# A change to a kernel

A Trainium2 kernel in raw Bass. Each change is traced through the code before it is run; then its result is given, and at the end why.

## The inputs

The reference program's inputs, by name, type and shape:

~~~text
x: float32 [8, 100, 512]
ctx_1024: float32 [8, 722, 512]
mask_BxS2_bk0: bool [8, 722]
L0_ffn_gate: float32 [512, 16]
L0_ffn_W1: float32 [16, 512, 1024]
L0_ffn_b1: float32 [16, 1024]
L0_ffn_W2: float32 [16, 1024, 512]
L0_ffn_b2: float32 [16, 512]
L1_xattn_ln_x_g: float32 [512]
L1_xattn_ln_x_b: float32 [512]
L1_xattn_ln_l_g: float32 [512]
L1_xattn_ln_l_b: float32 [512]
L1_xattn_q_gamma: float32 [64]
L1_xattn_k_gamma: float32 [64]
L1_xattn_W_q: float32 [512, 512]
L1_xattn_W_kv: float32 [512, 1024]
L1_xattn_W_out: float32 [512, 512]
L1_xattn_b_out: float32 [512]
L1_ffn_Wg: float32 [4, 512]
L1_ffn_bg: float32 [4]
L1_ffn_Wi: float32 [2048, 512]
L1_ffn_Wo: float32 [512, 2048]
L1_ffn_A: float32 [4, 4, 512]
L1_ffn_B: float32 [4, 2048, 4]
~~~

## The kernel

This version passes the check below. Parts that the changes do not touch are left out, as marked.

~~~python
import numpy as np
import concourse.bass as bass
from concourse import mybir
from contextlib import ExitStack
FP32 = mybir.dt.float32
BF16 = mybir.dt.bfloat16
I32 = mybir.dt.int32
U32 = mybir.dt.uint32
ALU = mybir.AluOpType
ACT = mybir.ActivationFunctionType
AX = mybir.AxisListType.X
B, S, D = 8, 100, 512
C = 722
P = 128
KD = D // P
CT = -(-C // P)
# ... lines 17 to 23 stand in the diff
E_N, H = 16, 1024
HJ = H // P
TOPK = 3
SLOT_TILES = B * S * TOPK // P + E_N
XT = B * S
KC = P
NK = KC + S
NG = 3
NTB = SLOT_TILES + NG
BIG = 1e30
EPS = 1e-5
def allocator(nc, ctx):
# ... lines 36 to 40 left out
    def sb(name, shape, dt=FP32):
        return ctx.enter_context(nc.sbuf_tensor(name, shape, dt))
    def pb(name, shape):
        n = 1
        for m in shape[1:]:
            n *= m
        bank = ctx.enter_context(nc.psum_tensor(name, [P, 512], FP32))[0:shape[0], 0:n]
        return bank if len(shape) == 2 else bank.rearrange("p (a b) -> p a b", b=shape[2])
    def sem(name):
        used.append(nc.alloc_semaphore(name))
        return used[-1]
    return sb, pb, sem
def make_linker(eng, sem):
    def link(ins):
        sem[1] += 1
        ins.then_inc(sem[0], 1)
        eng.wait_ge(sem[0], sem[1])
    return link
def distances(nc, io, res):
    ctx = ExitStack()
    with ctx:
        sb, pb, sem = allocator(nc, ctx)
# ... lines 63 to 66 left out
        mv = sb("mv_a", [S, B, 2])
# ... lines 68 to 77 left out
        ds = sb("ds", [P, 2, CT, ST])
        tp = [pb(f"tpa{i}", [P, KD, P]) for i in range(2)]
        pbb = [pb(f"pbb{i}", [P, 512]) for i in range(2)]
        pd = [[pb(f"pd{i}", [P, 512]) for i in range(2)], [t[:, :, :].rearrange("p k s -> p (k s)") for t in tp]]
        pa = [pb(f"pa{i}", [P, CT]) for i in range(2)]
# ... lines 83 to 85 left out
        st_ok, var_ok, rs_ok, xl_ok = sem("st_ok"), sem("var_ok"), sem("rs_ok"), sem("xl_ok")
        tp_ok, xt_ok, xq_ok, bb_mm, bb_ok = sem("tp_ok"), sem("xt_ok"), sem("xq_ok"), sem("bb_mm"), sem("bb_ok")
        aa_ok, pd_ok, d2_ok, ds_ok = sem("aa_ok"), sem("pd_ok"), sem("d2_ok"), sem("ds_ok")
# ... lines 89 to 94 stand in the diff
        flag, one8, runs, pos = sb("flag", [P, B]), sb("one8", [P, B]), sb("runs", [P, B]), res["pos"]
        prk, ptk = pbb[1][:, 400:400 + CT * B], pbb[1][:, 400 + CT * B:400 + 2 * CT * B]
        m0, m_in, lower0, tri_ok, kept_ok, rk_ok = (sem(n) for n in ("m0", "m_in", "lower0", "tri_ok", "kept_ok", "rk_ok"))
        block = ctx.enter_context(nc.Block())
        def keep_ranks(dve, link):
# ... lines 100 to 107 left out
            link(dve.scalar_tensor_tensor(pos[:, :, :], pos[:, :, :], 1.0, kept[:, :, :], ALU.add, ALU.mult))
            link(dve.tensor_scalar(pos[:, :, :], pos[:, :, :], -1.0, None, ALU.add))
            link(dve.tensor_scalar(flag[:, :], off[:, CT, :], float(KC), None, ALU.is_gt))
            link(dve.tensor_tensor_scan(runs[:, :], one8[:, :], flag[:, :], 0.0, ALU.mult, ALU.add))
            dve.tensor_copy(res["flag"][:, 0:B], flag[:, :])
            dve.tensor_scalar(res["flag"][:, B:B + 1], runs[:, B - 1:B], 1.0, None, ALU.is_ge)
            link(dve.tensor_copy(res["runs"][:, 1:B + 1], runs[:, :]))
        def store(act, b):
# ... lines 116 to 130 stand in the diff
            for b in range(B):
                if b >= NCT:
# ... lines 133 to 137 left out
            for b in range(B - NCT - 1, B):
                load_cost(sp, b)
# ... lines 140 to 145 stand in the diff
            pool.affine_select(out=ident[:, :], in_=ident[:, :], compare_op=ALU.not_equal, fill=1.0, base=0,
                               pattern=[[-1, P]], channel_multiplier=1).then_inc(id1, 1)
            pool.memset(lower[:, :], 1.0).then_inc(lower0, 1)
            pool.memset(onesb[:, :], 1.0).then_inc(tri_ok, 1)
            pool.wait_ge(lower0, 1)
            pool.affine_select(out=lower[:, :], in_=lower[:, :], compare_op=ALU.is_gt, fill=0.0, base=0,
                               pattern=[[1, P]], channel_multiplier=-1).then_inc(tri_ok, 1)
            pool.wait_ge(m_in, 16 * CT)
            pool.tensor_copy(kept[:, :, :], mask8[:, :, :]).then_inc(kept_ok, 1)
            pool.memset(ds[:, :, :, 0:PAD], BIG).then_inc(pads_set, 1)
        @block.vector
        def _(dve):
            link = make_linker(dve, res["dve_chain"])
            dve.memset(d2[:, :, :, :], 0.0).then_inc(zf, 1)
            for g in range(B // 2):
# ... lines 161 to 163 left out
                dve.tensor_scalar(rstd[:, bs], mv[:, bs, 1], EPS, None, ALU.add).then_inc(var_ok, 1)
                dve.wait_ge(st_ok, g + 1)
                link(dve.reciprocal(rstd[:, bs], rstd[:, bs]))
                for b in (2 * g, 2 * g + 1):
                    dve.tensor_scalar(xl[:, b, :], x_sb[:, b, :], mv[:, b, 0:1], rstd[:, b:b + 1],
                                      ALU.subtract, ALU.mult).then_inc(xl_ok, 1)
# ... lines 170 to 177 left out
            def squares(b):
                dve.wait_ge(aa_mm, b + 1)
                dve.tensor_copy(aa[:, b * CT:b * CT + CT - 1], pa[b % 2][:, 0:CT - 1])
                dve.tensor_copy(aa[0:CR[-1], b * CT + CT - 1:b * CT + CT], pa[b % 2][0:CR[-1], CT - 1:CT]).then_inc(aa_ok, 1)
# ... lines 182 to 205 left out
        def roots(act, b):
            act.wait_ge(rs_ok, b + 1)
            if b >= 2:
                act.wait_ge(ds_out[b % 2], 32 * (b // 2))
            if b == 0:
                act.wait_ge(pads_set, 1)
            act.activation(ds[:, b % 2, :, PAD:ST], d2[:, b % 2, :, :], ACT.Sqrt).then_inc(ds_ok, 1)
            store(act, b)
        @block.scalar
        def _(act):
            def keep_T(b):
                act.wait_ge(tp_ok, b + 1)
                act.activation(xlT[:, :, b * S:(b + 1) * S], tp[b % 2][:, :, 0:S], ACT.Copy, scale=-2.0).then_inc(xt_ok, 1)
# ... lines 219 to 226 left out
            for n in range(B + 3):
                if n < B:
# ... lines 229 to 231 left out
                    act.activation(cq[n % 2][:, :, :], cT[n % NCT][:, :, :], ACT.Square).then_inc(cq_ok, 1)
                if n == 0:
                    for g in range(2):
                        act.wait_ge(xt_ok, 4 * g + 4)
                        act.activation(xlq[:, :, g * 400:(g + 1) * 400], xlT[:, :, g * 400:(g + 1) * 400], ACT.Square,
                                       scale=0.5).then_inc(xq_ok, 1)
# ... lines 238 to 240 left out
        def _(pe):
# ... lines 242 to 274 left out
            pe.matmul(prk[:, :], lower[:, :], kept[:, :, :].rearrange("p t b -> p (t b)"), start=True, stop=True).then_inc(rk_ok, 1)
# ... lines 276 to 283 left out
                products(n)
def warp(nc, io, res):
# ... lines 286 to 327 stand in the diff
            pool.iota(where[:, :, 0], pattern=[[0, CT]], base=0, channel_multiplier=1,
                      allow_small_or_imprecise_dtypes=True).then_inc(cs, 1)
            pool.iota(where[:, :, 1], pattern=[[1, CT]], base=0, channel_multiplier=0,
                      allow_small_or_imprecise_dtypes=True).then_inc(cs, 1)
            pool.memset(onesw[:, :], 1.0).then_inc(cs, 1)
            pool.iota(base[:, :], pattern=[[C, B]], base=0, channel_multiplier=0,
                      allow_small_or_imprecise_dtypes=True).then_inc(cs, 1)
            pool.wait_ge(cs, 5)
        def select(pool, b):
            if b >= 2:
                pool.wait_ge(idx_mm, b - 1)
            for t in range(CT):
                ins = pool.tensor_scalar(sel[b % 2][:, t, :], slots_row[:, :], pos[:, t, b:b + 1], None, ALU.is_equal)
            ins.then_inc(sel_ok, 1)
# ... lines 342 to 350 left out
        def read_index(act, b):
            act.wait_ge(idx_mm, b + 1)
            act.copy(idxf[:, b:b + 1], pidx[b % 2][:, 0:1])
            act.copy(t128[:, b:b + 1], pidx[b % 2][:, 1:2])
            act.copy(fill[:, b, :], pfil[b % 2][0:S, :]).then_inc(idx_rd, 1)
        def finish_index(pool):
            pool.wait_ge(idx_rd, B)
            pool.tensor_scalar(t128[:, :], t128[:, :], float(P), None, ALU.mult).then_inc(idx_step, 1)
            pool.wait_ge(idx_step, 1)
            pool.tensor_tensor(idxf[:, :], idxf[:, :], t128[:, :], ALU.add).then_inc(idx_step, 1)
            pool.wait_ge(idx_step, 2)
# ... lines 362 to 501 stand in the diff
    link(ins)
    for i in range(n):
        ins = dve.bn_aggr(mv[:, i, :], stats[:, i, :])
    link(ins)
def route(nc, io, res):
    ctx = ExitStack()
    with ctx:
# ... lines 509 to 518 stand in the diff
        prob = sb("prob", [S, B, E_N])
        lmax, lsum = sb("lmax", [S, B]), sb("lsum", [S, B])
# ... lines 521 to 527 left out
        before = sb("before", [S, S])
        tot = sb("tot", [S, B, E_N])
        off = sb("off", [S, B + 1, E_N])
        ntile, tiles_to, one_e = sb("ntile", [S, E_N]), sb("tiles_to", [S, E_N]), sb("one_e", [S, E_N])
        slot = sb("slot", [S, B, E_N])
# ... lines 533 to 539 stand in the diff
        tile0, slot0, token = sb("tile0", [S, NT + 1]), sb("slot0", [S, P]), sb("token", [S, TOPK, B])
        tnum, within, dump = sb("tnum", [S, KB]), sb("within", [S, KB]), sb("dump", [P, 2])
        where_to = sb("where_to", [P, NT])
        ptab = pb("ptab", [P, 3 * NT])
        over_ok, tile_ok, of_ok, in_ok, tab_mm, idx_ok, kept_rows = (sem(n) for n in (
            "over_ok", "tile_ok", "of_ok", "in_ok", "tab_mm", "idx_ok", "kept_rows"))
        px = [pb(f"px{i}", [S, D]) for i in range(2)]
        pt = [pb(f"pt{i}", [P, KD, P]) for i in range(2)]
# ... lines 548 to 554 stand in the diff
        block = ctx.enter_context(nc.Block())
# ... lines 556 to 565 stand in the diff
                sp.wait_ge(xn_ok, b + 1)
                sp.dma_start(res["sum_d"][b * S:(b + 1) * S, :], x_sb[:, b, :]).then_inc(kept_rows, 16)
                sp.dma_start(res["xn_d"][b * S:(b + 1) * S, :], xn[:, b, :]).then_inc(kept_rows, 16)
            sp.wait_ge(kept_rows, 32 * B)
        @block.gpsimd
        def _(pool):
            pool.iota(iota_e[:, :], pattern=[[1, E_N]], base=0, channel_multiplier=0,
# ... lines 573 to 575 left out
            pool.affine_select(out=before[:, :], in_=before[:, :], compare_op=ALU.is_gt, fill=0.0, base=0,
                               pattern=[[1, S]], channel_multiplier=-1).then_inc(cs_ok, 1)
# ... lines 578 to 590 left out
            pool.tensor_tensor(of_tile[:, :, 0, :], over[:, :, 0:NT], over[:, :, 1:NT + 1], ALU.subtract).then_inc(tile_ok, 1)
            pool.wait_ge(tile_ok, 1)
            pool.tensor_tensor(of_tile[:, :, 1, :], of_tile[:, :, 0, :],
                               token[:, :, :].rearrange("p k b -> p (k b)").unsqueeze(2).broadcast_to([S, KB, NT]), ALU.mult).then_inc(of_ok, 1)
            pool.tensor_tensor(of_tile[:, :, 2, :], of_tile[:, :, 0, :],
                               res["gates"][:, :, :].rearrange("p k b -> p (k b)").unsqueeze(2).broadcast_to([S, KB, NT]), ALU.mult).then_inc(of_ok, 1)
            pool.wait_ge(idx_ok, 1)
            pool.wait_ge(kept_rows, 32 * B)
            for i in range(NG):
                pool.indirect_dma_start(out=res["xg_sb"][:, i, :], out_offset=None, in_=res["xn_d"],
                                        in_offset=bass.IndirectOffsetOnAxis(ap=res["gidx"][:, i:i + 1], axis=0)).then_inc(res["xg_in"][i], 16)
        @block.tensor
        def _(pe):
# ... lines 604 to 618 left out
            def logits(b):
                if b == 0:
                    pe.wait_ge(gate_in, 16)
# ... lines 622 to 650 left out
        def _(dve):
            link = make_linker(dve, res["dve_chain"])
            dve.memset(one_e[:, :], 1.0)
            def widen(b):
                n, m = b * CT, b % NPF * CT
                dve.wait_ge(path_in[b], 32)
                if b >= NPF:
                    dve.wait_ge(px_ok, b - NPF + 1)
                dve.tensor_copy(pathf[:, m:m + CT - 1, :], pathb[:, n:n + CT - 1, :])
                dve.tensor_copy(pathf[0:CR[-1], m + CT - 1, :], pathb[0:CR[-1], n + CT - 1, :]).then_inc(pathf_ok, 1)
# ... lines 661 to 667 left out
            for b in range(B):
# ... lines 669 to 675 left out
                dve.tensor_scalar(rstd[:, b:b + 1], mv[:, b, 1:2], EPS, None, ALU.add).then_inc(var_ok, 1)
                dve.wait_ge(st_ok, b + 1)
                link(dve.reciprocal(rstd[:, b:b + 1], rstd[:, b:b + 1]))
                dve.tensor_scalar(xn[:, b, :], x_sb[:, b, :], mv[:, b, 0:1], rstd[:, b:b + 1], ALU.subtract, ALU.mult).then_inc(xn_ok, 1)
# ... lines 680 to 741 left out
INNER, HEADS, DH = 512, 8, 64
NKD = C + S
def experts(nc, io, res):
    ctx = ExitStack()
    with ctx:
        sb, pb, sem = allocator(nc, ctx)
# ... lines 748 to 754 left out
        stats, mv = sb("stats_e", [S, 2, B, 6]), sb("mv_e", [S, 2, B, 2])
# ... lines 756 to 762 left out
        ph = [bank[:, 0:P] for bank in banks]
        py = pb("py", [P, D])
# ... lines 765 to 781 left out
        def _(sp):
            def bias(e, u):
# ... lines 784 to 844 left out
        def _(act):
# ... lines 846 to 850 left out
            with act.Fori(0, E_N - 1, 2) as e:
                for u in range(2):
                    t0, t1 = tiles_of(act, e + u)
                    with act.Fori(t0, t1) as w:
                        for j in range(HJ):
                            act.wait_ge(h_mm, 8 * w + j + 1)
                            act.activation(hT[:, j, :], ph[j % NH][:, :], ACT.Relu,
                                           bias=b1[:, bass.ds((e + u) * HJ + j, 1)]).then_inc(relu_ok, 1)
# ... lines 859 to 878 left out
            dve.tensor_scalar(kb[:, :, 0:KC], res["fill"][:, :, :], -BIG, BIG, ALU.mult, ALU.add)
# ... lines 880 to 951 left out
def attend(nc, io, res):
    ctx = ExitStack()
    with ctx:
        sb, pb, sem = allocator(nc, ctx)
        ident, rows, lat = res["ident"], res["rows_k"], res["lat"]
# ... lines 957 to 974 left out
        least = [sb(f"least{u}", [S, HEADS]) for u in range(2)]
# ... lines 976 to 995 left out
        LAT = KC
# ... lines 997 to 1004 left out
        def product(pe, n, idx):
            c0, c1 = (LAT, NK) if idx in (0, 1, 3) else (0, KC)
# ... lines 1007 to 1020 left out
        def scores(pe, b, u, h):
            pe.wait_ge(least_ok, 8 * b + h + 1)
            lo = DH * (h % 2)
# ... lines 1024 to 1124 left out
        def _(act):
# ... lines 1126 to 1135 left out
            def prepare(n, u, i):
                first = isinstance(n, int) and n == 0
                if i == 1:
                    act.wait_ge(t_mm, 6 * n + 2)
                    for k in range(KD):
                        ins = act.activation(lnT[:, k, LAT:NK], bt[:, k * P:k * P + S], ACT.Identity,
                                             scale=vec[:, 2, k:k + 1], bias=vec[:, 3, k:k + 1])
# ... lines 1143 to 1280 left out
def attend_full(nc, io, res):
# ... lines 1282 to 1287 left out
    with ctx:
        sb, pb, sem = allocator(nc, ctx)
# ... lines 1290 to 1292 left out
        stats, mv, rstd = sb("stats_d", [P, CT, 6]), sb("mv_d", [P, CT, 2]), sb("rstd_d", [P, CT])
        spare = [res["tiles"][:, B + i * NT:B + (i + 1) * NT, :] for i in range(3)]
        rows = spare[0]
# ... lines 1296 to 1300 left out
        bias = sb("bias_d", [S, NKD])
# ... lines 1302 to 1304 left out
        low, least, total, rtot = sb("low_d", [S, 2]), sb("least_d", [S, 1]), sb("total_d", [S, HEADS]), sb("rtot_d", [S, HEADS])
# ... lines 1306 to 1329 left out
        def _(pe):
            def body(b, r):
# ... lines 1332 to 1336 left out
                def turned(dst, src, rr):
# ... lines 1338 to 1357 left out
                for h in range(HEADS):
                    lo, c, hd = DH * (h % 2), h // 2, slice(h * DH, (h + 1) * DH)
# ... lines 1360 to 1398 left out
        def _(dve):
# ... lines 1400 to 1403 left out
            def body(b, r):
# ... lines 1405 to 1474 left out
                for h in range(HEADS):
                    take()
                    for i, bank in enumerate((b0, b1)):
                        dve.tensor_tensor_reduce(out=sc[:, i * HALF:(i + 1) * HALF], in0=bank[0:S, 0:HALF], in1=bias[:, i * HALF:(i + 1) * HALF],
                                                 scale=1.0, scalar=3e38, op0=ALU.add, op1=ALU.min, accum_out=low[:, i:i + 1])
# ... lines 1480 to 1507 left out
def feed_forward(nc, io, res):
    ctx = ExitStack()
    with ctx:
        sb, pb, sem = allocator(nc, ctx)
        x_sb, ident, ones = res["x"], res["ident"], res["ones"]
        Wi, WoT = res["Wmem"][:, :].rearrange("p (k f) -> p k f", f=F), sb("WoT", [P, FJ, D])
# ... lines 1514 to 1516 left out
        stats, mv, rstd = sb("stats_f", [S, B, 6]), sb("mv_f", [S, B, 2]), sb("rstd_f", [S, B])
        xn = sb("xn_f", [S, B, D])
# ... lines 1519 to 1538 left out
        turned = [bx] * 4 + bank + [bx]
# ... lines 1540 to 1592 left out
        def _(pe):
# ... lines 1594 to 1633 left out
            def base(i):
# ... lines 1635 to 1644 left out
            def down(i):
# ... lines 1646 to 1679 left out
        def _(dve):
            link = make_linker(dve, res["dve_chain"])
            for g in range(0, B, 2):
# ... lines 1683 to 1687 left out
                dve.tensor_scalar(rstd[:, g:g + 2], mv[:, g:g + 2, 1], EPS, None, ALU.add).then_inc(var_ok, 1)
                dve.wait_ge(root_ok, g // 2 + 1)
                link(dve.reciprocal(rstd[:, g:g + 2], rstd[:, g:g + 2]))
                for b in two:
                    dve.tensor_scalar(xn[:, b, :], x_sb[:, b, :], mv[:, b, 0:1], rstd[:, b:b + 1], ALU.subtract, ALU.mult).then_inc(xn_ok, 1)
# ... lines 1693 to 1699 left out
            dve.tensor_tensor(sc4, sc4, lmax[:, :].unsqueeze(2).broadcast_to([S, B, E_L]), ALU.subtract).then_inc(sub_ok, 1)
# ... lines 1701 to 1728 left out
            for i in range(4):
# ... lines 1730 to 1732 left out
                dve.tensor_tensor(wdiag[i % 2][:, :, :], ident[0:S, 0:S].unsqueeze(1).broadcast_to([S, B // 2, S]),
                                  top[:, g * B // 2:(g + 1) * B // 2, k:k + 1].broadcast_to([S, B // 2, S]), ALU.mult).then_inc(rep_ok, 1)
# ... lines 1735 to 1738 left out
            def weigh(i, k):
# ... lines 1740 to 1743 left out
                dve.scalar_tensor_tensor((h1, h2)[k][i % 2][:, :], bank[i % NBK][:, 0:NT4], 0.0, wb[k][:, g * NT4:(g + 1) * NT4],
                                         ALU.max, ALU.mult).then_inc((read1, read2)[k], 1)
# ... lines 1746 to 1749 left out
            def finish(b):
                dve.wait_ge(back_mm, b + 1)
                dve.tensor_tensor(x_sb[:, b, :], x_sb[:, b, :], turned[b][0:S, :], ALU.add).then_inc(acc_rd, 1)
# ... lines 1753 to 1765 left out
def build(nc, io, scratch):
    ctx = ExitStack()
    with ctx:
        sb, pb, sem = allocator(nc, ctx)
        res = dict(scratch)
# ... lines 1771 to 1776 left out
        res["fill"] = sb("fill", [S, B, KC], BF16)
        res["xg_sb"] = sb("xg_sb", [P, NG, D])
        res["Wmem"] = sb("Wmem", [P, 2 * KD * H])
        res["W_first"] = res["Wmem"][:, 0:KD * H].rearrange("p (k h) -> p k h", h=H)
        res["W_second"] = res["Wmem"][:, KD * H:2 * KD * H].rearrange("p (j d) -> p j d", d=D)
        res["w1_in"], res["w2_in"] = [sem(f"w1_in{u}") for u in range(2)], [sem(f"w2_in{u}") for u in range(2)]
        res["xg_in"] = [sem(f"xg_in{i}") for i in range(NG)]
        res["table"] = sb("table", [S, E_N + 2], I32)
# ... lines 1785 to 1795 stand in the diff
        res["rows_k"] = sb("rows_k", [P, B, D])
        res["kbias"] = sb("kbias", [S, B, NK])
        res["att"] = sb("att", [P, B, D])
        with ExitStack() as attn:
            def at(name, shape):
                return attn.enter_context(nc.sbuf_tensor(name, shape, FP32))
# ... lines 1802 to 1811 left out
def kernel(**inputs):
# ... lines 1813 to 1817 left out
    ctx_rows = _np.ascontiguousarray(inputs["ctx_1024"])
    arrays = {"x": _np.ascontiguousarray(inputs["x"]), "ctx": ctx_rows,
# ... lines 1820 to 1834 left out
              "ctxT": _np.ascontiguousarray(ctx_rows.transpose(0, 2, 1))}
    io = {n: nc.dram_tensor("in_" + n, a.shape, _mybir.dt.from_np(a.dtype), kind="ExternalInput").ap() for n, a in arrays.items()}
    io["out"] = nc.dram_tensor("out", (8, 100, 512), FP32, kind="ExternalOutput").ap()
# ... lines 1838 to 1844 stand in the diff
~~~

## The check

Each version is built for the chip and then run in the instruction-level simulator with its race detector on. The run must end, and the outputs must be finite and agree with the reference within bounds. A version can fail by a data race, a semaphore race, a deadlock, NaN or inf, wrong values, a read of memory that it has not written, or a refusal by the build. The simulator fills memory that was never written with NaN and refuses most reads of bytes that still belong to an earlier tile. The race detector takes semaphore waits and drains, with what follows from them, as order. Queue order serves between TensorE's matmuls and transposes, except in the row-tile case below; on another engine it does not order a compute instruction's write after an earlier compute instruction's read, whatever the distance. It also counts as data races, when nothing orders them, two engines on one PSUM bank and 32-partition quadrant, reads included; two matmuls from different row tiles of one tiling mode into one bank and quadrant; and two Pool instructions in which different Q7 cores both read or both write the same 16 partitions, the cores being counted from each operand's start partition. A wait on an engine's compute instruction covers its earlier compute instructions. Most reads of SBUF or PSUM bytes last written under another tensor's name are refused, padding included.

## Change 1, to the kernel above

~~~diff
--- before.py
+++ after.py
@@ -17,7 +17,7 @@
 CR = [min(P, C - P * t) for t in range(CT)]
 NB = P // B
 BL = -(-C // NB)
-SK = 2
+SK = 1
 ST = S + SK * (NB - 1)
 PAD = ST - S
 CP = NB * BL
@@ -89,6 +89,8 @@
         ds_out = [sem(f"ds_out{i}") for i in range(2)]
         zf, pads_set = sem("zf"), sem("pads_set")
         TPT = 3
+        below = sb("below", [CP - C, B, ST])
+        below_set, below_out = sem("below_set"), sem("below_out")
         mask8, kept = sb("mask8", [P, CT, B], mybir.dt.uint8), sb("kept", [P, CT, B], BF16)
         lower, onesb = sb("lower", [P, P], BF16), sb("onesb", [P, P], BF16)
         tot, off = sb("tot_k", [P, CT, B]), sb("off_k", [P, CT + 1, B])
@@ -116,15 +118,19 @@
             act.wait_ge(ds_ok, b + 1)
             act.dma_start(res["dist"][b, 0:P * (CT - 1), :].rearrange("(t p) j -> p t j", p=P),
                          ds[:, b % 2, 0:CT - 1, :]).then_inc(ds_out[b % 2], 16)
-            act.dma_start(res["dist"][b, P * (CT - 1):CP, :], ds[0:CP - P * (CT - 1), b % 2, CT - 1, :]).then_inc(ds_out[b % 2], 16)
+            act.dma_start(res["dist"][b, P * (CT - 1):C, :], ds[0:CR[-1], b % 2, CT - 1, :]).then_inc(ds_out[b % 2], 16)
         def load_cost(sp, b):
             sp.wait_ge(ds_out[b % 2], 32 * (b // 2 + 1))
             blocks = bass.AP(tensor=res["dist"].tensor, offset=b * CP * ST + PAD, ap=[[BL * ST - SK, NB], [1, BL * ST]])
-            sp.dma_start(res["cost_mem"][b:P:B, 0:BL * ST], blocks).then_inc(res["c_in"], 16)
+            if b == 0:
+                sp.wait_ge(below_out, 16)
+            sp.dma_start(res["cost_mem"][b * NB:(b + 1) * NB, 0:BL * ST], blocks).then_inc(res["c_in"], 16)
         @block.sync
         def _(sp):
             for g in range(B // 2):
                 sp.dma_start(x_sb[:, 2 * g:2 * g + 2, :], io["x"][2 * g:2 * g + 2].rearrange("b s d -> s b d")).then_inc(x_in[g], 16)
+            sp.wait_ge(below_set, 1)
+            sp.dma_start(res["dist"][:, C:CP, :].rearrange("b r s -> r b s"), below[:, :, :]).then_inc(below_out, 16)
             sp.wait_ge(m0, 1)
             for t in range(CT):
                 sp.dma_start(mask8[0:CR[t], t, :], io["maskT"][t * P:t * P + CR[t], :]).then_inc(m_in, 16)
@@ -140,6 +146,7 @@
         @block.gpsimd
         def _(pool):
             pool.memset(mask8[:, :, :], 0).then_inc(m0, 1)
+            pool.memset(below[:, :, :], BIG).then_inc(below_set, 1)
             pool.memset(ident[:, :], 0.0).then_inc(id0, 1)
             pool.memset(ones[:, :], 1.0).then_inc(on, 1)
             pool.wait_ge(id0, 1)
@@ -286,42 +293,80 @@
     ctx = ExitStack()
     with ctx:
         sb, pb, sem = allocator(nc, ctx)
-        cost_mem, cost = res["cost_mem"], res["cost"]
-        path = cost_mem[:, 0:(BL + 2) * ST // 2].bitcast(BF16).rearrange("p (a s) -> p a s", s=ST)
-        rise = cost_mem[:, (BL + 2) * ST // 2:(BL + 2) * ST].bitcast(BF16).rearrange("p (a s) -> p a s", s=ST)
-        reach_mem = sb("reach_mem", [P, (BL + 2) * ST])
-        reach = reach_mem[:, 0:(BL + 1) * (ST + 1)].rearrange("p (a s) -> p a s", s=ST + 1)
-        UP = (BL + 1) * (ST + 1)
-        reach_up = res["Wmem"][:, 0:UP].rearrange("p (a s) -> p a s", s=ST + 1)
-        path_down = reach_up[:, :, :].rearrange("p a s -> p (a s)")[:, 0:BL * ST // 2 + 1].bitcast(BF16)[:, 0:BL * ST].rearrange("p (a s) -> p a s", s=ST)
-        step_min = sb("step_min", [P, BL])
-        lastrow = sb("lastrow", [P, 1])
-        down = sb("down", [P, P])
-        up = sb("up", [P, P], BF16)
-        move = reach_mem[:, 0:(BL + 2) * ST // 2].bitcast(BF16).rearrange("p (a s) -> p a s", s=ST)
-        CH = ST // 2
-        late = res["ctx_rows"][:, (B - 1) * CT:B * CT, :].rearrange("p t d -> p (t d)")
-        best = late[:, 0:BL * CH].rearrange("p (a s) -> p a s", s=CH)
-        moved = sem("moved")
-        diag = res["Wmem"][:, UP:UP + BL * CH // 2].bitcast(BF16).rearrange("p (a s) -> p a s", s=CH)
-        flow = sb("flow", [P, BL + 2], BF16)
-        into = sb("into", [P, BL + 1], BF16)
-        ph = [pb(f"ph{i}", [P, 512]) for i in range(4)]
-        c_in, k_set, k2_set = res["c_in"], sem("k_set"), sem("k2_set")
-        scanned, handed, scanned_r, handed_r = sem("scanned"), sem("handed"), sem("scanned_r"), sem("handed_r")
-        least, flowed, summed = sem("least"), sem("flowed"), sem("summed")
-        p_out = sem("p_out")
-        ctx_rows, rows_in = res["ctx_rows"], sem("rows_in")
-        turned, row_out = sem("turned"), sem("row_out")
-        last_rows = C - (NB - 1) * BL
-        U = len(ph)
-        pos, fill = res["pos"], res["fill"]
+        ctx_rows, pos, fill = res["ctx_rows"], res["pos"], res["fill"]
+        rowwise = res["cost_mem"][:, 0:BL * ST].rearrange("p (a s) -> p s a", s=ST)
+        cost = res["Wmem"][:, 0:ST * BL].rearrange("p (s a) -> p s a", a=BL)
+        reach = res["reach_mem"][:, 0:(ST + 1) * (BL + 1)].rearrange("p (s a) -> p s a", a=BL + 1)
+        NC, NO = 2 * BL + 1, 2 * BL + 2
+        late = ctx_rows[:, (B - 2) * CT:B * CT, :].rearrange("p t d -> p (t d)")
+        code = late[:, 0:ST * NC // 2 + 1].bitcast(BF16)[:, 0:ST * NC].rearrange("p (s c) -> p s c", c=NC)
+        walk = res["cost_mem"][:, 0:ST * NO // 2].bitcast(BF16).rearrange("p (s c) -> p s c", c=NO)
+        enter = sb("enter", [P, NC], BF16)
+        path = res["path_sb"]
+        CW, W0, WN = 15, ST * BL, 15 * BL
+        diag_left, up_lower = [[res["Wmem"][:, W0 + (2 * i + j) * WN:W0 + (2 * i + j + 1) * WN].rearrange("p (s a) -> p s a", a=BL)
+                                for i in range(2)] for j in range(2)]
+        lower = ctx_rows[:, (B - 4) * CT:(B - 2) * CT, :].rearrange("p t d -> p (t d)")[:, 0:ST * BL].rearrange("p (s a) -> p s a", a=BL)
+        LEFT_CODE, FLOOR = -7.0, -9.0
+        OWN = 6
+        own_low, own_left, own_off = (sb("own_low", [P, OWN, BL]), sb("own_left", [P, OWN, BL], BF16), sb("own_off", [P, OWN, BL], BF16))
+        seed = sb("seed", [P, 1])
+        one, minus2, minus3, tiny, lastrow = (sb(n, [P, w]) for n, w in (("one", 1), ("minus2", 1), ("minus3", 1), ("tiny", 1), ("lastrow", B)))
         sel = [res["xg_sb"][:, i, 0:CT * KC // 2].bitcast(BF16).rearrange("p (t c) -> p t c", c=KC) for i in range(2)]
         slots_row, where, onesw = sb("slots_row", [P, KC]), sb("where", [P, CT, 2], BF16), sb("onesw", [P, P], BF16)
         idxf, t128, base = sb("idxf", [P, B]), sb("t128", [P, B]), sb("base_k", [P, B])
         pidx, pfil = [pb(f"pidx{i}", [P, 2]) for i in range(2)], [pb(f"pfil{i}", [P, KC]) for i in range(2)]
+        c_in, rows_in = res["c_in"], sem("rows_in")
+        edge0, edge_ok, const_ok = sem("edge0"), sem("edge_ok"), sem("const_ok")
+        cost_ok, least, handed, scanned = sem("cost_ok"), sem("least"), sem("handed"), sem("scanned")
+        differ, signs, mixed, kind, kind_rd, code_ok = (sem(n) for n in ("differ", "signs", "mixed", "kind", "kind_rd", "code_ok"))
+        act_step = [sem("act_step"), 0]
+        entered, handed_r, scanned_r, walked, path_ok = (sem(n) for n in ("entered", "handed_r", "scanned_r", "walked", "path_ok"))
         cs, sel_ok, idx_mm, idx_rd, idx_step = sem("cs_k"), sem("sel_ok"), sem("idx_mm"), sem("idx_rd"), sem("idx_step")
+        p_out = [sem(f"p_out{b}") for b in range(B)]
+        last_rows = C - (NB - 1) * BL
+        assert last_rows < BL
         block = ctx.enter_context(nc.Block())
+        turns = [(0, 4), (4, 16)] + [(q, min(q + 16, ST)) for q in range(16, ST, 16)]
+        chunks = [(q, q + CW) for q in range(0, 6 * CW, CW)] + [(6 * CW, 102), (102, ST - OWN)]
+        own = (ST - OWN, ST)
+        copies = [(99, ST), (83, 99), (67, 83), (51, 67), (35, 51), (19, 35), (7, 19), (2, 7), (0, 2)]
+        from_above = [(i - 1) % NB + NB * (i // NB) for i in range(32)]
+        from_below = [(i + 1) % NB + NB * (i // NB) for i in range(32)]
+        def subtract(pool, i):
+            q0, q1 = chunks[i]
+            w, u = q1 - q0, i % 2
+            pool.wait_ge(scanned, q1)
+            if i >= 2:
+                pool.wait_ge(code_ok, i - 1)
+                pool.wait_ge(kind_rd, i - 1)
+            pool.tensor_tensor(diag_left[u][:, 0:w, :], reach[:, q0:q1, 0:BL], reach[:, q0:q1, 1:BL + 1], ALU.subtract).then_inc(differ, 1)
+            pool.tensor_tensor(up_lower[u][:, 0:w, :], reach[:, q0 + 1:q1 + 1, 0:BL], lower[:, q0:q1, :], ALU.subtract).then_inc(differ, 1)
+        def mix(pool, i):
+            w, u = chunks[i][1] - chunks[i][0], i % 2
+            pool.wait_ge(signs, i + 1)
+            pool.tensor_tensor(up_lower[u][:, 0:w, :], up_lower[u][:, 0:w, :], diag_left[u][:, 0:w, :], ALU.subtract).then_inc(mixed, 1)
+        def last_code(pool, i):
+            (q0, q1), u = chunks[i], i % 2
+            pool.wait_ge(kind, i + 1)
+            pool.tensor_scalar(code[:, q0:q1, NC - 1], up_lower[u][:, 0:q1 - q0, 0], 2.0, None, ALU.is_lt).then_inc(kind_rd, 1)
+        def take_signs(act, link, i):
+            w, u = chunks[i][1] - chunks[i][0], i % 2
+            x, y = diag_left[u][:, 0:w, :], up_lower[u][:, 0:w, :]
+            act.wait_ge(differ, 2 * i + 2)
+            link(act.activation(y, y, ACT.Sign))
+            act.activation(x, x, ACT.Sign, bias=tiny[:, 0:1])
+            act.activation(y, y, ACT.Copy, scale=4.0).then_inc(signs, 1)
+        def take_kind(act, link, i):
+            (q0, q1), u = chunks[i], i % 2
+            y = up_lower[u][:, 0:q1 - q0, :]
+            act.wait_ge(mixed, i + 1)
+            link(act.activation(y, y, ACT.Relu))
+            link(act.activation(y, y, ACT.Abs, bias=minus3[:, 0:1]))
+            act.activation(y, y, ACT.Square, bias=minus2[:, 0:1]).then_inc(kind, 1)
+            act.wait_ge(kind, i + 1)
+            act.activation(code[:, q0:q1, NC - 2:0:-2], y, ACT.Identity, scale=-2.0, bias=one[:, 0:1])
+            act.activation(code[:, q0:q1, NC - 3:1:-2], y[:, :, 1:BL], ACT.Identity, scale=1.0, bias=minus2[:, 0:1]).then_inc(code_ok, 1)
         def keep_constants(pool):
             pool.iota(slots_row[:, :], pattern=[[1, KC]], base=0, channel_multiplier=0,
                       allow_small_or_imprecise_dtypes=True).then_inc(cs, 1)
@@ -362,140 +407,128 @@
             pool.tensor_tensor(idxf[:, :], idxf[:, :], base[:, :], ALU.add).then_inc(idx_step, 1)
             pool.wait_ge(idx_step, 3)
             pool.tensor_copy(res["idx_k"][:, :], idxf[:, :])
-        def turn_rows(eng, copy, rows):
-            eng.wait_ge(scanned, SK + 2 * (ST - SK))
-            for a in rows:
-                copy(reach_up[:, BL - a, :], reach[:, a, :]).then_inc(turned, 1)
-        def moves(dve, c, link):
-            cd, cu, cl = reach_up[:, 1:BL + 1, c:c + CH], reach_up[:, 1:BL + 1, c + 1:c + CH + 1], reach_up[:, 0:BL, c:c + CH]
-            mv, rs = move[:, 1:BL + 1, c:c + CH], rise[:, 1:BL + 1, c:c + CH]
-            dve.tensor_tensor(mv, cl, cu, ALU.is_lt)
-            link(dve.tensor_tensor(best[:, :, :], cu, cl, ALU.min))
-            link(dve.tensor_tensor(diag[:, :, :], cd, best[:, :, :], ALU.is_le))
-            link(dve.tensor_tensor(mv, mv, diag[:, :, :], ALU.is_gt))
-            link(dve.tensor_tensor(mv, mv, diag[:, :, :], ALU.subtract))
-            link(dve.tensor_scalar(rs, mv, 0.0, None, ALU.is_equal))
-        def rows_out(eng, copy, rows):
-            eng.wait_ge(scanned_r, ST)
-            for a in rows:
-                copy(path_down[:, a, :], path[:, BL - a, :]).then_inc(row_out, 1)
         @block.sync
         def _(sp):
             for b in range(B):
-                if b == B - 1:
-                    sp.wait_ge(moved, 1)
+                if b == B - 4:
+                    sp.wait_ge(scanned, ST)
+                    sp.wait_ge(code_ok, len(chunks))
+                if b == B - 2:
+                    sp.wait_ge(scanned_r, ST)
                 sp.dma_start(ctx_rows[:, b * CT:b * CT + CT - 1, :],
                              io["ctx"][b, 0:P * (CT - 1), :].rearrange("(t p) d -> p t d", p=P)).then_inc(rows_in, 16)
                 sp.dma_start(ctx_rows[0:CR[-1], b * CT + CT - 1, :], io["ctx"][b, P * (CT - 1):C, :]).then_inc(rows_in, 16)
-            sp.wait_ge(row_out, BL)
-            for k in range(NB):
-                r = BL if k < NB - 1 else last_rows
-                sp.dma_start(res["path"][:, k * BL:k * BL + r, :],
-                             path_down[k * B:(k + 1) * B, 0:r, SK * k:SK * k + S]).then_inc(p_out, 16)
-            sp.wait_ge(p_out, 16 * NB)
+            for b in range(B):
+                sp.wait_ge(p_out[b], 16)
+                sp.dma_start(res["pathb"][:, b * CT:b * CT + CT - 1, :],
+                             res["path"][b, 0:P * (CT - 1), PAD:ST].rearrange("(t p) j -> p t j", p=P)).then_inc(res["path_in"][b], 16)
+                sp.dma_start(res["pathb"][0:CR[-1], b * CT + CT - 1, :], res["path"][b, P * (CT - 1):C, PAD:ST]).then_inc(res["path_in"][b], 16)
             sp.wait_ge(rows_in, 32 * B)
         @block.gpsimd
         def _(pool):
-            pool.memset(reach[:, 0, 0:SK + 1], BIG).then_inc(k_set, 1)
-            pool.memset(reach[:, 1:BL + 1, 0], BIG).then_inc(k_set, 1)
-            pool.memset(down[:, :], 0.0).then_inc(k_set, 1)
-            pool.memset(up[:, :], 0.0).then_inc(k_set, 1)
-            pool.memset(lastrow[:, :], 0.0).then_inc(k_set, 1)
-            pool.wait_ge(k_set, 5)
-            pool.affine_select(out=lastrow[:, :], in_=lastrow[:, :], compare_op=ALU.is_gt, fill=1.0, base=P - B,
-                               pattern=[[0, 1]], channel_multiplier=-1).then_inc(k2_set, 1)
-            pool.memset(reach[0:B, 0, 0:1], 0.0).then_inc(k2_set, 1)
-            pool.affine_select(out=down[:, :], in_=down[:, :], compare_op=ALU.not_equal, fill=1.0, base=B,
-                               pattern=[[-1, P]], channel_multiplier=1).then_inc(k2_set, 1)
-            pool.wait_ge(k2_set, 3)
-            pool.affine_select(out=down[:, :], in_=down[:, :], compare_op=ALU.not_equal, fill=1.0, base=B - P,
-                               pattern=[[-1, P]], channel_multiplier=1).then_inc(k2_set, 1)
-            pool.affine_select(out=up[:, :], in_=up[:, :], compare_op=ALU.not_equal, fill=1.0, base=-B,
-                               pattern=[[-1, P]], channel_multiplier=1).then_inc(k2_set, 1)
+            pool.memset(reach[:, 0, :], BIG).then_inc(edge0, 1)
+            pool.memset(lastrow[:, :], 0.0).then_inc(edge0, 1)
+            pool.memset(one[:, :], 1.0).then_inc(const_ok, 1)
+            pool.memset(minus2[:, :], -2.0).then_inc(const_ok, 1)
+            pool.memset(minus3[:, :], -3.0).then_inc(const_ok, 1)
+            pool.memset(tiny[:, :], -1e-35).then_inc(const_ok, 1)
+            pool.wait_ge(edge0, 2)
+            for b in range(B):
+                pool.affine_select(out=reach[:, 0, 0:1], in_=reach[:, 0, 0:1], compare_op=ALU.not_equal, fill=0.0, base=-NB * b,
+                                   pattern=[[0, 1]], channel_multiplier=1).then_inc(edge_ok, 1)
+                pool.wait_ge(edge_ok, b + 1)
+            for b in range(B):
+                pool.affine_select(out=lastrow[:, b:b + 1], in_=lastrow[:, b:b + 1], compare_op=ALU.not_equal, fill=1.0,
+                                   base=-(NB * b + NB - 1), pattern=[[0, 1]], channel_multiplier=1).then_inc(edge0, 1)
+            pool.memset(code[:, :, 0:1], -1.0).then_inc(const_ok, 1)
             keep_constants(pool)
-            select(pool, 0)
-            select(pool, 1)
-            turn_rows(pool, pool.tensor_copy, range(1, BL + 1, 8))
-            for b in range(2, B):
+            subtract(pool, 0)
+            for i in range(len(chunks)):
+                mix(pool, i)
+                if i + 1 < len(chunks):
+                    subtract(pool, i + 1)
+                last_code(pool, i)
+            for b in range(B):
                 select(pool, b)
             finish_index(pool)
-            rows_out(pool, pool.tensor_copy, range(1, BL, 8))
         @block.scalar
         def _(act):
-            turn_rows(act, act.copy, [a for a in range(0, BL + 1, 3) if a % 8 != 1])
-            for b in range(B):
-                read_index(act, b)
-            rows_out(act, act.copy, [a for a in range(0, BL, 3) if a % 8 != 1])
-        def col(a):
-            return a.rearrange("p a o -> p (a o)")
+            link = make_linker(act, act_step)
+            act.wait_ge(c_in, 16 * B)
+            act.wait_ge(const_ok, 5)
+            for s0, s1 in turns[0:3]:
+                act.copy(cost[:, s0:s1, :], rowwise[:, s0:s1, :]).then_inc(cost_ok, 1)
+            for i in range(len(chunks)):
+                if i + 3 < len(turns):
+                    s0, s1 = turns[i + 3]
+                    act.copy(cost[:, s0:s1, :], rowwise[:, s0:s1, :]).then_inc(cost_ok, 1)
+                take_signs(act, link, i)
+                take_kind(act, link, i)
+            assert len(turns) <= len(chunks) + 3
+            for i, (q0, q1) in enumerate(copies):
+                act.wait_ge(scanned_r, ST - q0)
+                act.copy(path[:, :, q0:q1].rearrange("p a s -> p s a"), walk[:, q0:q1, NC - 2:0:-2]).then_inc(path_ok, 1)
+                for b in (2 * i, 2 * i + 1):
+                    if b < B and i < B // 2:
+                        read_index(act, b)
+            act.wait_ge(path_ok, len(copies))
+            for b in range(B):
+                blocks = bass.AP(tensor=res["path"].tensor, offset=b * CP * ST + PAD, ap=[[BL * ST - SK, NB], [1, BL * ST - SK]])
+                act.dma_start(blocks, path[b * NB:(b + 1) * NB, :, :].rearrange("p a s -> p (a s)")[:, 0:BL * ST - SK]).then_inc(p_out[b], 16)
         @block.tensor
         def _(pe):
-            pe.wait_ge(k2_set, 5)
-            def hand(s, u):
-                pe.wait_ge(scanned, min(s + 1, SK) + 2 * max(0, s + 1 - SK))
-                pe.matmul(ph[u][:, 0:1], down[:, :], reach[:, BL, s + 1:s + 2], start=True, stop=True).then_inc(handed, 1)
-            for s in range(ST - SK):
-                hand(s, s % U)
             pe.wait_ge(cs, 5)
             for b in range(B):
                 choose(pe, b)
-            def hand_back(n, s, u):
-                pe.wait_ge(scanned_r, n + 1)
-                pe.matmul(ph[u][:, 0:1], up[:, :], path[:, BL + 1, s:s + 1], start=True, stop=True).then_inc(handed_r, 1)
-            for n in range(ST - SK):
-                hand_back(n, ST - 1 - n, n % U)
         @block.vector
         def _(dve):
             link = make_linker(dve, res["dve_chain"])
-            dve.wait_ge(k2_set, 5)
-            dve.wait_ge(c_in, 16 * B)
-            assert last_rows < BL
-            def step(s, u):
+            dve.memset(enter[:, :], FLOOR)
+            dve.wait_ge(edge_ok, B)
+            for s in range(ST):
                 if s:
-                    dve.wait_ge(scanned, min(s, SK) + 2 * max(0, s - SK))
-                dve.tensor_tensor(step_min[:, :], col(reach[:, 1:BL + 1, s:s + 1]),
-                                  col(reach[:, 0:BL, s:s + 1]), ALU.min).then_inc(least, 1)
-                if u is not None:
-                    dve.wait_ge(handed, s - SK + 1)
-                    dve.tensor_copy(reach[:, 0, s + 1:s + 2], ph[u][:, 0:1]).then_inc(scanned, 1)
+                    dve.wait_ge(scanned, s)
+                dve.tensor_tensor(lower[:, s, :], reach[:, s, 1:BL + 1], reach[:, s, 0:BL], ALU.min).then_inc(least, 1)
+                dve.stream_shuffle(reach[:, s + 1, 0:1], reach[:, s, BL:BL + 1], from_above).then_inc(handed, 1)
+                for i, (s0, s1) in enumerate(turns):
+                    if s == s0:
+                        dve.wait_ge(cost_ok, i + 1)
                 dve.wait_ge(least, s + 1)
-                dve.tensor_tensor_scan(col(reach[:, 1:BL + 1, s + 1:s + 2]), step_min[:, :],
-                                       col(cost[:, :, s:s + 1]), reach[:, 0, s + 1:s + 2] if u is None else ph[u][:, 0:1],
+                dve.wait_ge(handed, s + 1)
+                dve.tensor_tensor_scan(reach[:, s + 1, 1:BL + 1], lower[:, s, :], cost[:, s, :], reach[:, s + 1, 0:1],
                                        ALU.min, ALU.add).then_inc(scanned, 1)
-            for s in range(SK):
-                step(s, None)
-            for s in range(SK, ST):
-                step(s, (s - SK) % U)
-            turn_rows(dve, dve.tensor_copy, [a for a in range(BL + 1) if a % 3 and a % 8 != 1])
-            dve.memset(path[:, 0, :], 0.0)
-            dve.memset(rise[:, 0, :], 1.0)
-            dve.memset(rise[:, BL + 1, :], 0.0)
-            dve.wait_ge(turned, BL + 1)
-            dve.memset(move[:, 0, :], 0.0)
-            link(dve.memset(move[:, BL + 1, :], 0.0))
-            for c in range(0, ST, CH):
-                moves(dve, c, link)
-            seed = dve.memset(into[:, :], 0.0)
-            link(seed)
-            dve.sem_inc(moved, 1)
-            link(dve.tensor_copy(into[:, BL - last_rows:BL - last_rows + 1], lastrow[:, 0:1]))
-            def back(n, s, u):
+            q0, q1 = own
+            up, lf, dg = reach[:, q0 + 1:q1 + 1, 0:BL], reach[:, q0:q1, 1:BL + 1], reach[:, q0:q1, 0:BL]
+            lo, le, od = own_low[:, :, :], own_left[:, :, :], own_off[:, :, :]
+            dve.wait_ge(scanned, ST)
+            dve.tensor_tensor(lo, up, lf, ALU.min)
+            link(dve.tensor_tensor(le, lf, up, ALU.is_lt))
+            dve.tensor_scalar(le, le, 3.0, 1.0, ALU.mult, ALU.add)
+            link(dve.tensor_tensor(od, lo, dg, ALU.is_lt))
+            link(dve.tensor_tensor(od, le, od, ALU.mult))
+            dve.tensor_scalar(code[:, q0:q1, NC - 2:0:-2], od, -2.0, 1.0, ALU.mult, ALU.add)
+            dve.tensor_scalar(code[:, q0:q1, NC - 3:1:-2], od[:, :, 1:BL], -2.0, None, ALU.add)
+            dve.tensor_scalar(code[:, q0:q1, NC - 1], od[:, :, 0], 2.0, None, ALU.is_lt)
+            dve.memset(enter[:, 0:NC - 1:2], 0.0)
+            dve.memset(walk[:, ST - 1, 0:1], 0.0)
+            dve.wait_ge(edge0, 2 + B)
+            link(dve.tensor_reduce(seed[:, :], lastrow[:, :], AX, ALU.add))
+            r = 2 * (BL - last_rows)
+            link(dve.tensor_copy(enter[:, r:r + 1], seed[:, :]))
+            for n in range(ST):
+                q = ST - 1 - n
                 if n:
                     dve.wait_ge(scanned_r, n)
-                    dve.tensor_tensor(flow[:, :], col(move[:, :, s + 1:s + 2]), col(path[:, :, s + 1:s + 2]),
-                                      ALU.mult).then_inc(flowed, 1)
-                    dve.wait_ge(flowed, n)
-                    dve.tensor_tensor(into[:, :], flow[:, 1:BL + 2], flow[:, 0:BL + 1], ALU.subtract).then_inc(summed, 1)
-                    dve.wait_ge(summed, n)
-                if u is not None:
-                    dve.wait_ge(handed_r, n - SK + 1)
-                dve.tensor_tensor_scan(col(path[:, 1:BL + 2, s:s + 1]), col(rise[:, 0:BL + 1, s:s + 1]), into[:, :],
-                                       0.0 if u is None else ph[u][:, 0:1], ALU.mult, ALU.max).then_inc(scanned_r, 1)
-            for n in range(SK):
-                back(n, ST - 1 - n, None)
-            for n in range(SK, ST):
-                back(n, ST - 1 - n, (n - SK) % U)
-            rows_out(dve, dve.tensor_copy, [a for a in range(BL) if a % 3 and a % 8 != 1])
+                    dve.scalar_tensor_tensor(enter[:, 0:NC - 1:2], walk[:, q + 1, 2:NO:2], LEFT_CODE, walk[:, q + 1, 0:NO - 2:2],
+                                             ALU.is_equal, ALU.max).then_inc(entered, 1)
+                    dve.stream_shuffle(walk[:, q, 0:1], walk[:, q + 1, NO - 1:NO], from_below).then_inc(handed_r, 1)
+                    dve.wait_ge(entered, n)
+                    dve.wait_ge(handed_r, n)
+                for i, (c0, c1) in enumerate(chunks):
+                    if q == c1 - 1:
+                        dve.wait_ge(code_ok, i + 1)
+                dve.tensor_tensor_scan(walk[:, q, 1:NO], code[:, q, :], enter[:, :], walk[:, q, 0:1],
+                                       ALU.mult, ALU.max).then_inc(scanned_r, 1)
 def layernorm_stats(link, dve, src, stats, mv, n):
     for i in range(n):
         ins = dve.bn_stats(stats[:, i, :], src[:, i, :])
@@ -509,10 +542,10 @@
         sb, pb, sem = allocator(nc, ctx)
         x_sb, ctx_rows, ident, ones = res["x"], res["ctx_rows"], res["ident"], res["ones"]
         NPF = 2
-        pathb = res["cost_mem"][:, 0:B * CT * S // 2].bitcast(BF16).rearrange("p (t s) -> p t s", s=S)
-        pathf = sb("pathf", [P, NPF * CT, S])
+        pathb = res["pathb"]
+        pathf = res["cost_mem"][:, B * D:B * D + NPF * CT * S].rearrange("p (t s) -> p t s", s=S)
         gate_w = sb("gate_w", [P, KD, E_N])
-        xn = sb("xn", [S, B, D])
+        xn = res["cost_mem"][0:S, 0:B * D].rearrange("p (b d) -> p b d", d=D)
         stats, mv, rstd = sb("stats_c", [S, B, 6]), sb("mv_c", [S, B, 2]), sb("rstd_c", [S, B])
         xnT = [res["xg_sb"][:, i, 0:KD * S].rearrange("p (k s) -> p k s", k=KD) for i in range(2)]
         logit = sb("logit", [S, B, E_N])
@@ -533,7 +566,7 @@
         picked = sb("picked", [S, B, E_N])
         slotf = sb("slotf", [S, TOPK, B])
         KB, NT = TOPK * B, SLOT_TILES
-        in_tile = res["cost_mem"][0:S, B * CT * S // 2:B * CT * S // 2 + KB * P].rearrange("p (i j) -> p i j", j=P)
+        in_tile = res["reach_mem"][0:S, 0:KB * P].rearrange("p (i j) -> p i j", j=P)
         spare = ctx_rows[0:S, :, :].rearrange("p t d -> p (t d)")
         over = spare[:, 0:KB * (NT + 1)].rearrange("p (i t) -> p i t", t=NT + 1)
         of_tile = spare[:, KB * (NT + 1):KB * (4 * NT + 1)].rearrange("p (i c t) -> p i c t", c=3, t=NT)
@@ -548,7 +581,7 @@
         pl = pb("pl", [S, B, E_N])
         prank = pb("prank", [S, B * E_N])
         ptot = pb("ptot", [S, B, E_N])
-        path_in, gate_in = [sem(f"path_in{b}") for b in range(B)], sem("gate_in")
+        path_in, gate_in = res["path_in"], sem("gate_in")
         pathf_ok, px_ok, x_ok, var_ok, st_ok, xn_ok = (sem(n) for n in ("pathf_ok", "px_ok", "x_ok", "var_c", "st_c", "xn_ok"))
         pt_ok, xnT_ok, pl_ok, sub_ok, exp_ok, cs_ok = (sem(n) for n in ("pt_ok", "xnT_ok", "pl_ok", "sub_ok", "exp_ok", "cs_ok"))
         cs0, hot_ok, rank_ok = (sem(n) for n in ("cs0", "hot_ok", "rank_ok"))
@@ -556,10 +589,6 @@
         @block.sync
         def _(sp):
             sp.dma_start(gate_w[:, :, :], io["gate"].rearrange("(k p) e -> p k e", p=P)).then_inc(gate_in, 16)
-            for b in range(B):
-                sp.dma_start(pathb[:, b * CT:b * CT + CT - 1, :],
-                             res["path"][b, 0:P * (CT - 1), :].rearrange("(t p) j -> p t j", p=P)).then_inc(path_in[b], 16)
-                sp.dma_start(pathb[0:CR[-1], b * CT + CT - 1, :], res["path"][b, P * (CT - 1):C, :]).then_inc(path_in[b], 16)
             sp.dma_start(res["W_first"], io["W1"][0].rearrange("(k p) h -> p k h", p=P)).then_inc(res["w1_in"][0], 16)
             sp.dma_start(res["W_second"], io["W2"][0].rearrange("(j p) d -> p j d", p=P)).then_inc(res["w2_in"][0], 16)
             for b in range(B):
@@ -1785,11 +1814,14 @@
         res["flag"], res["runs"] = sb("flags", [P, B + 1], I32), sb("runs_n", [P, B + 1], I32)
         res["attn_in"], res["vec_in"], res["vec_ok"] = sem("attn_in"), sem("vec_in"), sem("vec_ok")
         res["c_in"] = sem("c_in")
+        res["path_in"] = [sem(f"path_in{b}") for b in range(B)]
         res["dve_chain"] = [sem("dve_chain"), 0]
         with ExitStack() as rows:
-            res["cost_mem"] = rows.enter_context(nc.sbuf_tensor("cost_mem", [P, (BL + 2) * ST], FP32))
-            res["cost"] = res["cost_mem"][:, 0:BL * ST].rearrange("p (a s) -> p a s", s=ST)
+            res["cost_mem"] = rows.enter_context(nc.sbuf_tensor("cost_mem", [P, (BL + 1) * ST], FP32))
             distances(nc, io, res)
+            res["reach_mem"] = rows.enter_context(nc.sbuf_tensor("reach_mem", [P, (ST + 1) * (BL + 1)], FP32))
+            res["path_sb"] = res["reach_mem"][:, 0:BL * ST // 2].bitcast(BF16).rearrange("p (a s) -> p a s", s=ST)
+            res["pathb"] = res["reach_mem"][:, BL * ST // 2:BL * ST // 2 + B * CT * S // 2].bitcast(BF16).rearrange("p (t s) -> p t s", s=S)
             res["ctx_rows"] = rows.enter_context(nc.sbuf_tensor("ctx_rows", [P, B * CT, D], FP32))
             warp(nc, io, res)
             route(nc, io, res)
@@ -1838,7 +1870,7 @@
     sc = {"dist": nc.dram_tensor("dist", (8, CP, ST), FP32, kind="Internal").ap(),
           "xn_d": nc.dram_tensor("xn_d", (XT, D), FP32, kind="Internal").ap(),
           "sum_d": nc.dram_tensor("sum_d", (XT + P, D), FP32, kind="Internal").ap(),
-          "path": nc.dram_tensor("path", (8, 722, 100), BF16, kind="Internal").ap()}
+          "path": nc.dram_tensor("path", (8, CP, ST), BF16, kind="Internal").ap()}
     build(nc, io, sc)
     r = _run(nc, [{"in_" + n: a for n, a in arrays.items()}], core_ids=[0])
     return r.results[0]["out"]
~~~

### Trace

1. Hunks in order.
- Constants: SK 2→1, so NB=16, BL=46, ST=100+15=115, PAD=15, CP=736, last_rows=722−690=32.
- `distances`: new `below` [14,8,115], `below_set`, `below_out`; the last-tile store stops at C; `load_cost` lands on partitions b*16..b*16+15.
- `warp`: forward and backward recurrences rewritten with `stream_shuffle` in place of TensorE hand-offs; codes made by Pool and ScalarE in `code`; path goes through DRAM.
- `route`: `pathb`, `pathf`, `xn`, `in_tile` move into `cost_mem` and `reach_mem`; the path loads leave its sync queue.
- `build`: `path_in`, a smaller `cost_mem`, `reach_mem`, `path_sb`, `pathb`. The DRAM `path` becomes (8,736,115).

2. Does `load_cost` read bytes of `dist` nobody wrote? Each batch has 16 blocks of 46*115=5290 elements, step 5289, offset 15. The last block ends at 15+15*5289+5290=84640=CP*ST, exactly the batch's end. Rows 0..721 come from the two stores, rows 722..735 from `below`. The first `load_cost` printed with `b == 0` does `sp.wait_ge(below_out, 16)`, and later loads follow it on the same sequencer; the store part is covered by `ds_out[b % 2]` at 32*(b//2+1). Block k, column s lands at row position 15−k+s, at most 129, which runs into the next row's 15 BIG pads. Closed.

3. Sizes. `cost_mem` has 47*115=5405 floats: `rowwise` 5290, `walk` 115*94/2=5405, `xn`+`pathf` 4096+1200=5296. `reach_mem` has 116*47=5452: `path_sb` 2645, then `pathb` to 5045, `in_tile` 3072. `Wmem` has 8192: 5290+4*690=8050. `code` takes 5348 of 6144 and `lower` 5290 of 6144. All fit.

4. Forward pass, s=0. `lower[:, 0, :]` reads `reach[:, 0, :]`, which Pool set before `edge_ok` reached 8. The shuffle writes `reach[:, 1, 0]`, and the scan waits `least` 1, `handed` 1 and `cost_ok` 1. For k=0 the shuffle wraps from k=15 of the same batch; that bottom row is a `below` row, so it stays near BIG (finite). Last trip s=114: `scanned` reaches 115. At s=112 the wait is `cost_ok` 9, and `turns` has 9 entries.

5. Can ScalarE and VectorE block each other? Before `take_signs(i)` ScalarE has copied turns up to i+3, so columns below 48+16i. Chunk i needs `scanned` 15(i+1) or less there. The last copy is emitted at i=5. No cycle.

6. Chunks are (0,15)…(75,90),(90,102),(102,109): eight. Pool: `subtract(0)`, then per i `mix(i)`, `subtract(i+1)`, `last_code(i)`. Reusing buffer u=i%2 waits `code_ok` i−1 and `kind_rd` i−1. For i=7 these are 6 and 6, available after chunk 5. Within a chunk the order is `differ` 2i+2, `signs` i+1, `mixed` i+1, `kind` i+1. `differ` is raised only after `scanned` q1. The count closes.

7. Overwriting `reach` by `path`: ScalarE's first copy waits `scanned_r` 16 (q0=99). By then VectorE has waited `code_ok` 8 at q=108, which follows Pool's `differ` 16, so every Pool read of `reach` is done; the VectorE reads for `own` precede its `scanned_r` increments. Closed.

8. Who writes each element of `code[:, q, :]`, 93 wide, before the backward scan reads it? Columns: 0 from Pool's memset; 91,89,…,1 and 90,…,2 from ScalarE; 92 from Pool:
`pool.tensor_scalar(code[:, q0:q1, NC - 1], ...).then_inc(kind_rd, 1)`.
For q=109..114 VectorE writes columns 1..92 itself, linked. Column 0 is covered by `const_ok` 5, waited on by ScalarE before any `cost_ok`, which VectorE waits on.

9. Is column 92 ordered for q<109? The backward scan waits only `dve.wait_ge(code_ok, i + 1)`. `code_ok` comes from ScalarE, after
`act.wait_ge(kind, i + 1)`,
and `kind` is ScalarE's own increment. Pool's `last_code(i)` also waits on `kind`, so it runs beside the two ScalarE activations, and `code_ok` i+1 says nothing of it. What else could cover it?
- Chunks 0..5: later `subtract` waits and later Pool increments cover them.
- Chunk 6: `last_code(6)` precedes `mix(7)` on Pool; ScalarE waits `mixed` 8 before `code_ok` 8, so it is covered, a wait on an engine's instruction covering its earlier ones.
- Chunk 7: `last_code(7)` is Pool's last instruction on chunks. It raises `kind_rd` to 8. The only printed wait on `kind_rd` is `pool.wait_ge(kind_rd, i - 1)`, at most 6.

10. Follow chunk 7. At n=6, q=108=c1−1, VectorE waits `scanned_r` 6, `entered` 6, `handed_r` 6 and `code_ok` 8, then scans `code[:, 108, :]`, column 92 included. Pool's write to `code[:, 102:109, 92]` has no path to that scan. Could another VectorE wait bring one? Its other waits are `edge_ok` 8, `edge0` 10, `cost_ok`, its own semaphores and the chain. The Pool increments among them precede `subtract(0)`, and `cost_ok` 9 is raised before `take_signs(5)`. The Pool instructions after `last_code(7)` reach TensorE through `sel_ok`, and ScalarE through `idx_mm`, neither of which VectorE waits on here. The whole VectorE program of `warp` is printed. The Trainium skill's architecture page says engines run in parallel and synchronise only through semaphores, so this is an unordered write and read of the same SBUF bytes, for q=108 down to 102. That the two are unordered does not depend on which finishes first.

11. Remaining places. Loads of `ctx_rows` for b≥4 wait `scanned` 115 and `code_ok` 8; those for b≥6 wait `scanned_r` 115. The b=6 and b=7 loads overwrite `code`, so they lack an order after `last_code(7)` too. `path` in DRAM: the 16 blocks of 5289 are contiguous, end at 15+16*5289=84639<84640, and the readers wait `p_out[b]`. `pathb` is read after `path_in[b]` 32. `in_tile` overlaps the first 427 floats of `pathb`; its writing lines are left out, though routing slots need every batch's logits, hence every widened path.

12. Does the `enter` buffer hold? The write at n waits `scanned_r` n, so the prior scan has read it; position 92 keeps FLOOR, and r=28 gets the seed after a link. Closed.

13. Ranking: the certain fault is the missing order between `last_code(7)` and the scan at q=108. No build refusal, deadlock or earlier unwritten read came out of the printed lines. Since no chain of waits exists on any schedule, the forecast is that the race detector reports a data race on `code`, Pool write against VectorE read.

Verdict before the run: it fails with a data race (chance of passing: 7 in 100).

### Result

The version failed with a data race.

~~~text
RaceCondition: Single-core race (core 0)
READ(ctx_rows) without proper synchronization with prior op WRITE(ctx_rows) which is Pool instruction #76, but this READ is only synchronized with Pool instructions through #75.
Prior Instruction I-1001 :  PL TensorScalarPtr wait:S[kind]>=8 out=[dt.bfloat16@ctx_rows_set+46442:[[49152, 128], [93, 7]]] in=[dt.float32@Wmem_set+7360:[[8192, 128], [46, 7]], 2] op0=AluOpType.is_lt reverse0=False op1=AluOpType.bypass reverse1=False apply_transpose=False is_tensor_scalar_addr=False is_scalar_tensor_tensor=False is_tensor_tensor_scan=False negate_second_output=False  update:S[kind_rd]++1
Current Instruction I-2119 : DVE TensorScalarPtr wait:S[code_ok]>=8 out=[dt.bfloat16@cost_mem_set+10153:[[10810, 128], [1, 93]]] in=[dt.bfloat16@ctx_rows_set+46908:[[49152, 128], [1, 93]], dt.bfloat16@cost_mem_set+10152:[[10810, 128], [1, 1]], dt.bfloat16@enter_set:[[93, 128], [1, 93]]] op0=AluOpType.mult reverse0=False op1=AluOpType.max reverse1=False apply_transpose=False is_tensor_scalar_addr=False is_scalar_tensor_tensor=True is_tensor_tensor_scan=True negate_second_output=False  update:S[scanned_r]++1
~~~

## Trying a fix

Steps 9 and 10 found this. Pool instruction #76, I-1001 (`wait:S[kind]>=8`), is `last_code(7)`; I-2119 is VectorE's scan at q=108, which waits only `code_ok` 8. The scan needs `kind_rd` 8 too, and through `scanned_r` that wait also orders step 11's loads.

~~~diff
--- before.py
+++ after.py
@@ -528,4 +528,5 @@
                     if q == c1 - 1:
                         dve.wait_ge(code_ok, i + 1)
+                        dve.wait_ge(kind_rd, i + 1)
                 dve.tensor_tensor_scan(walk[:, q, 1:NO], code[:, q, :], enter[:, :], walk[:, q, 0:1],
                                        ALU.mult, ALU.max).then_inc(scanned_r, 1)
~~~

`kind_rd` rises once per chunk, to 8, so every new wait can be met, and `last_code` waits only for `kind`, which needs nothing from the backward pass. Later increments follow the counted ones through `mixed` and `kind`, so no semaphore race is expected. The b=6 and b=7 loads are ordered through `scanned_r`. The main risk is a second fault that the race hid, in the left-out `route` lines where `in_tile` overlaps `pathb`. Chance of passing: 82 in 100.

The patched version passed the check.

The run confirms that `kind_rd` 8 supplies the missing order; the patched version was not run on a chip. The patch cures the fault. After the wait for 8, those for chunks 6 to 0 ask nothing more. It gives up only the freedom to scan before that Pool write. ScalarE could instead have waited for `kind_rd` before it raised `code_ok`, which was not run. Besides the wait for `code_ok` 8 that the message prints, the scan also follows waits for `scanned_r`, `entered` and `handed_r`, each 6; none of them orders it after `last_code(7)`. The worry over `in_tile` in left-out `route` lines was a guess; no second fault appeared.

## Why change 1 failed

The rule comes from the message, and the Trainium skill's architecture page agrees: engines synchronise only through semaphores, so a reader of bytes filled by two engines needs an order after both. Before the change, VectorE computed `move` and `rise` itself and linked them, so the backward scan met no Pool code write.

A run on a chip could go wrong too: the same page calls unsynchronised access to one memory a real hazard. A stale column 92 could hand a wrong value to the neighbouring block; whether timing hides it is not run.

The trace in hindsight. The trace's forecast was right. Steps 9 and 10 decided it: they compared who raises `code_ok` with who writes column 92, and singled out chunk 7 at q=108. Step 4's "near BIG" is false as a size: each `below` row adds BIG again, so the bottom row holds at least twice BIG and climbs to several times it. It stays finite and at least BIG, which is what the step needed.

Step 11 rested on left-out lines for the writes of `in_tile`. Its second fault, a load overwriting `code` without an order after `last_code(7)`, touches that write's bytes only with the b=7 load, since the b=6 load ends at float 3072 of `late` and chunk 7 starts at float 4743. It is gone in the patched version: VectorE waits for `kind_rd` 8 before the later `scanned_r` increments, and those loads wait for `scanned_r` 115. The pass settles, for the check, the doubts of steps 2 to 8 and 12, the cover of column 0 through `cost_ok` in step 8 included, since the scans at q=114 to 109 read that column before any wait that the patch adds.

To carry over. When two engines each fill part of one buffer, check that the reader is ordered after both writers, directly or through another engine's waits, and look hardest at the last loop trip, where no later instruction of the second engine covers its final write.
